# A change to a kernel

A Trainium2 kernel in raw Bass. Each change is traced through the code before it is run; then its result is given, and at the end why.

## The inputs

From the reference program:

~~~python
kernel_name = 'mk_vit_tower_d1_tok_img1024_r4_2ecd1b'
~~~

The reference program's inputs, by name, type and shape:

~~~text
x: float32 [32, 96, 96, 3]
L0_tok_W_proj: float32 [256, 768]
L0_tok_b_proj: float32 [256]
L0_tok_pos_emb: float32 [36, 256]
L0_attn_Wq: float32 [256, 256]
L0_attn_Wk: float32 [256, 256]
L0_attn_Wv: float32 [256, 256]
L0_attn_Wo: float32 [256, 256]
L0_ffn_gate_w: float32 [8, 256]
L0_ffn_w1: float32 [8, 256, 704]
L0_ffn_w2: float32 [8, 704, 256]
L0_ffn_w3: float32 [8, 256, 704]
L0_ffn_sw1: float32 [256, 384]
L0_ffn_sw2: float32 [384, 256]
L0_ffn_sw3: float32 [256, 384]
~~~

## The kernel

This version passes the check below. Parts that the changes do not touch are left out, as marked.

~~~python
from contextlib import ExitStack
import concourse.bass as bass
from concourse import mybir
F32 = mybir.dt.float32
F16 = mybir.dt.float16
I32 = mybir.dt.int32
U32 = mybir.dt.uint32
ALU = mybir.AluOpType
ACT = mybir.ActivationFunctionType
AX = mybir.AxisListType
P = 128
IMAGES, SIDE, CH, PATCH = 32, 96, 3, 16
PER_SIDE = SIDE // PATCH
SEQ = PER_SIDE * PER_SIDE
TOK = IMAGES * SEQ
D = 256
DC = D // P
PD = PATCH * PATCH * CH
PDC = PD // P
RUN = PATCH * CH
TILES = TOK // P
HEADS, HD = 16, 16
GIMG = 3
GT = GIMG * SEQ
GROUPS = -(-IMAGES // GIMG)
GPAD = GROUPS * GT
E, HID, SHID = 8, 704, 384
# ... lines 28 to 31 left out
BLOCKS = (2 * TOK + E * (P - 1)) // P
SLOTS = BLOCKS * P
W1, W3, W2, WEXP = 0, DC * HID, 2 * DC * HID, 2 * DC * HID + HC * D
ROW = D + E + 1
SW = 2 * DC * SHID + SHC * D
# ... lines 37 to 42 stand in the diff
    ctx = ExitStack()
    with ctx:
        def sb(name, shape, dt=F32):
            return ctx.enter_context(nc.sbuf_tensor(name, shape, dt))
# ... lines 47 to 49 left out
        acc = nc.dram_tensor("acc", [TOK + P, D], F32, kind="Internal").ap()
        experts = sb("experts", [P, E * 2 * WEXP], F16)
        early = experts[:, 6 * 2 * WEXP:].bitcast(F32)
        stage = sb("stage", [P, 2, STAGE])
        px = early[:, 0:3 * PD].rearrange("p (s d) -> p s d", s=3)
# ... lines 55 to 61 stand in the diff
        vaug = early[:, o:o + 2 * HEADS * (HD + 1)].rearrange("p (a h d) -> p a h d", a=2, h=HEADS)
# ... lines 63 to 81 stand in the diff
        xT = fw[:, o:o + D].bitcast(F16).rearrange("p (h c q) -> p h c q", h=2, c=DC); o += D
        gate = fw[:, o:o + HID]; o += HID
# ... lines 84 to 88 left out
        xh1 = early[:, free:free + 3 * D].rearrange("p (s d) -> p s d", s=3)
        bias_b = early[:, free + 3 * D:free + 4 * D]
        ident = sb("ident", [P, P])
        tri = sb("tri", [P, P])
        ones = sb("ones", [P, P])
        amask = sb("amask", [P, GT])
        gnat = xh2[0:E, 0, 0:D]
# ... lines 96 to 103 stand in the diff
        rstd = sb("rstd", [P, TILES])
        rz = sb("rz", [P, 2, HEADS])
# ... lines 106 to 129 left out
        meta = sb("meta", [P, BLOCKS, E + 1])
        wts = sb("wts", [P, BLOCKS])
# ... lines 132 to 145 stand in the diff
            s(n)
        xv = x.rearrange("b (hp ph) w c -> (b hp) ph (w c)", ph=PATCH).rearrange("(j g) ph q -> g j ph q", g=3)
        outv = out.rearrange("b s d -> (b s) d")
        accv = acc[0:TOK, :].rearrange("(j t w) d -> t w j d", t=TILES, w=2)
        block = ctx.enter_context(nc.Block())
        def load_patches(eng, G, W):
            for w in range(2):
                c = (2 * W + w) * RUN
                eng.dma_start(px[64 * w:64 * w + 64, W, :].rearrange("p (a r) -> p a r", a=PATCH),
                              xv[G, :, :, c:c + RUN]).then_inc(s(f"px_in{W}"), 16)
        def expert_chunk(e, c):
# ... lines 157 to 159 left out
            rows = w2[bass.ds(e, 1)]
# ... lines 161 to 191 left out
        def expert_hi(act, e, c):
            off, size, _ = expert_chunk(e, c)
            split_hi(act, expert_at(e, 0, off, size), size, c, arrived(e, c))
        def expert_lo(dve, e, c):
            off, size, _ = expert_chunk(e, c)
            n = e * 6 + c + (4 if isinstance(e, int) and e >= 6 else 0)
            split_lo(dve, expert_at(e, 1, off, size), expert_at(e, 0, off, size), size, c, n)
# ... lines 199 to 201 left out
                     (6 * 48 if c % 2 == 0 else 6 * 64) + 16 * (c // 2) + 16)
# ... lines 203 to 216 stand in the diff
                    sp.wait_ge(s("px_tr"), 3 * (G - 1) + W + 1)
                    load_patches(sp, G, W)
# ... lines 219 to 227 left out
            for c in range(4):
                load_chunk(sp, 6, c, 36 + c, shared_chunk(c)[2])
# ... lines 230 to 239 stand in the diff
                sp.dma_start(xblk[:, a, :], slots_x[bass.ds(b * P, P), 0:D]).then_inc(s(f"x_in{a}"), 16)
            load(0, 0)
            load(1, 1)
            with sp.Fori(0, (BLOCKS - 3) // 2) as i:
                for a in (0, 1):
                    sp.wait_ge(s("bx_tr"), 2 * i + a + 1)
                    load(2 * i + a + 2, a)
            sp.wait_ge(s("bx_tr"), BLOCKS - 2)
            load(BLOCKS - 1, 0)
            sp.wait_ge(s("acc_add"), 16 * BLOCKS)
            sp.dma_start(outv, acc[0:TOK, :]).then_inc(s("out_s"), 16)
            sp.wait_ge(s("out_s"), 16)
        @block.gpsimd
        def _(pool):
            n = [0]
            def step(ins):
                n[0] += 1
                ins.then_inc(s("pool_step"), 1)
                pool.wait_ge(s("pool_step"), n[0])
            nc.gpsimd.memset(ident[:, :], 0.0)
            nc.gpsimd.memset(tri[:, :], 1.0)
            nc.gpsimd.memset(ones[:, :], 1.0)
# ... lines 262 to 275 stand in the diff
            nc.gpsimd.affine_select(out=amask[0:GT, :].rearrange("p (i q) -> p i q", i=GIMG),
                                    in_=amask[0:GT, :].rearrange("p (i q) -> p i q", i=GIMG),
# ... lines 278 to 285 stand in the diff
                nc.gpsimd.memset(thr[:, t:t + 1], float(P * t))
# ... lines 287 to 312 stand in the diff
                for k in range(2):
                    pool.indirect_dma_start(slots_x, bass.IndirectOffsetOnAxis(slot[:, k, T:T + 1], 0),
                                            xh2[:, T, :], None).then_inc(s("scat"), 16)
            pool.wait_ge(s("acc_init"), 32 * TILES)
            pool.wait_ge(s("meta_in"), 16)
            for b in range(BLOCKS):
# ... lines 319 to 321 left out
                pool.indirect_dma_start(acc, bass.IndirectOffsetOnAxis(meta[:, b, E:E + 1].bitcast(I32), 0),
# ... lines 323 to 408 stand in the diff
                    act.wait_ge(s("lg_mm"), T - 1)
                b = bank[2 + T % 2][:, 0:D]
# ... lines 411 to 421 stand in the diff
            nc.scalar.activation(ex, ldiff, ACT.Exp).then_inc(s("ex_s"), 1)
            def g_act(T):
# ... lines 424 to 426 left out
                nc.scalar.activation(gate[:, 0:SHID], bank[2 * (T % 2)][:, 0:SHID], ACT.Silu,
                                     scale=1 / (XS * WS)).then_inc(s("g_act"), 1)
            def g_hi(T):
# ... lines 430 to 435 stand in the diff
                    g_act(T + 1)
                g_hi(T)
# ... lines 438 to 444 stand in the diff
            def silu(b):
                for i in range(2):
                    act.wait_ge(s(f"bg{i}"), b + 1)
                    nc.scalar.activation(gate[:, i * HALF:(i + 1) * HALF], bank[2 * i][:, 0:HALF], ACT.Silu,
                                         scale=1 / (XS * WS)).then_inc(s(f"ba{i}"), 1)
            def h_hi(b):
                act.wait_ge(s("bh_tr"), b + 1)
                nc.scalar.activation(hidT[:, 0, 0:4, :].rearrange("p c q -> p (c q)"), bank[4][:, :], ACT.Copy,
                                     scale=HS).then_inc(s("bh_hi"), 1)
# ... lines 454 to 506 stand in the diff
                    pr = probs[0:GT, a, 4 * r:4 * r + 4, :]
                    v.scalar_tensor_tensor(pr, pr, 1.0, amask[0:GT, :].unsqueeze(1).to_broadcast([GT, 4, GT]),
                                           ALU.add, ALU.mult).then_inc(s("a_rdy"), 1)
            def o_norm(g, a):
                dve.wait_ge(s("o_mm"), g + 1)
                ov = bank[6][0:GT, 0:HEADS * (HD + 1)].rearrange("p (h d) -> p h d", h=HEADS)
                v.tensor_scalar(zz[0:GT, a, :], ov[:, :, HD], 2 * ATT_EPS, None, ALU.add).then_inc(s("o_z"), 1)
                dve.wait_ge(s("o_z"), g + 1)
                v.reciprocal(rz[0:GT, a, :], zz[0:GT, a, :]).then_inc(s("o_r"), 1)
# ... lines 516 to 569 stand in the diff
            n = [0]
            def step(ins):
                n[0] += 1
                ins.then_inc(s("rt"), 1)
                dve.wait_ge(s("rt"), n[0])
# ... lines 575 to 650 left out
            def y_add(T):
# ... lines 652 to 668 left out
            def mul(b):
                for i in range(2):
                    dve.wait_ge(s(f"ba{i}"), b + 1)
# ... lines 672 to 678 stand in the diff
                                       ALU.subtract).then_inc(s("bx_lo"), 1)
            def y_ev(b, a, added):
# ... lines 681 to 683 left out
                v.tensor_scalar(ysb[:, a, :], bank[6][:, 0:D], wts[:, bass.ds(b, 1)], 1 / (HS * WS),
                                ALU.mult, ALU.mult).then_inc(s("by_ev"), 1)
            def h_lo(b):
                dve.wait_ge(s("bh_hi"), 2 * b + 1)
                v.scalar_tensor_tensor(hidT[:, 1, 0:4, :].rearrange("p c q -> p (c q)"), bank[4][:, :], HS,
                                       hidT[:, 0, 0:4, :].rearrange("p c q -> p (c q)"), ALU.mult, ALU.subtract)
                dve.wait_ge(s("bh_hi"), 2 * b + 2)
# ... lines 691 to 715 stand in the diff
        def _(pe):
            t = nc.tensor
            pe.wait_ge(s("consts"), 1)
# ... lines 719 to 791 stand in the diff
                for r in range(4):
                    pe.wait_ge(s("a_rdy"), 4 * g + r + 1)
                    for i in range(4):
                        h = 8 * (i // 2) + 2 * r + i % 2
# ... lines 796 to 830 stand in the diff
                for k in range(DC):
                    ins = t.transpose(bank[2 + T % 2][:, k * P:(k + 1) * P], xh2[:, T, k * P:(k + 1) * P], ident[:, :])
                ins.then_inc(s("x2_tr"), 1)
            def logits(T):
                pe.wait_ge(s("x2_f"), T + 1)
                for k in range(DC):
# ... lines 837 to 857 stand in the diff
                for i in range(2):
# ... lines 859 to 964 left out
~~~

## The check

Each version is built for the chip and then run in the instruction-level simulator with its race detector on. The run must end, and the outputs must be finite and agree with the reference within bounds. A version can fail by a data race, a semaphore race, a deadlock, NaN or inf, wrong values, a read of memory that it has not written, or a refusal by the build. The simulator fills memory that was never written with NaN and refuses most reads of bytes that still belong to an earlier tile. The race detector takes semaphore waits and drains, with what follows from them, as order. Queue order serves between TensorE's matmuls and transposes, except in the row-tile case below; on another engine it does not order a compute instruction's write after an earlier compute instruction's read, whatever the distance. It also counts as data races, when nothing orders them, two engines on one PSUM bank and 32-partition quadrant, reads included; two matmuls from different row tiles of one tiling mode into one bank and quadrant; and two Pool instructions in which different Q7 cores both read or both write the same 16 partitions, the cores being counted from each operand's start partition. A wait on an engine's compute instruction covers its earlier compute instructions. Most reads of SBUF or PSUM bytes last written under another tensor's name are refused, padding included.

## Change 1, to the kernel above

~~~diff
--- before.py
+++ after.py
@@ -37,6 +37,8 @@
 STAGE = 3 * D
 LAST_CHUNKS = 6
 WS, XS, HS = 256.0, 256.0, 16.0
+PS, AS = 64.0, 64.0
+QSCALE = HD ** -0.5 * AS / (XS * WS)
 LN_EPS = 1e-5
 ATT_EPS = 1e-6
 def vit_moe(nc, x, w_proj, b_proj, pos_emb, wq, wk, wv, wo, gate_w, w1, w2, w3, sw1, sw2, sw3, out):
@@ -55,7 +57,7 @@
         probs = early[:, 0:2 * HEADS * GT].rearrange("p (a h q) -> p a h q", a=2, h=HEADS)
         o = 2 * HEADS * GT
         wproj_nat = early[:, o:o + DC * PD].rearrange("p (c d) -> p c d", c=DC)
-        qk = early[:, o:o + 2 * 6 * GT].rearrange("p (a m q) -> p a m q", a=2, m=6)
+        qk = early[:, o:o + 2 * 6 * GT].bitcast(F16).rearrange("p (a h m q) -> p a h m q", a=2, h=2, m=6)
         o += DC * PD
         w_nat = early[:, o:o + 4 * DC * D].rearrange("p (m c d) -> p m c d", m=4, c=DC)
         o += 4 * DC * D
@@ -63,19 +65,18 @@
         o += 2 * HEADS * (HD + 1)
         onorm = early[:, o:o + 2 * D].rearrange("p (a d) -> p a d", a=2)
         o += 2 * D
-        xg = early[:, o:o + 2 * DC * GT].rearrange("p (a c q) -> p a c q", a=2, c=DC)
         shared_w = sb("shared_w", [P, 2, SW], F16)
         xa = sb("xa", [P, DC * GPAD])
-        x1T = xa[:, :].rearrange("p (c t) -> p c t", c=DC)
+        x1T = xa[:, :].bitcast(F16).rearrange("p (h c t) -> p h c t", h=2, c=DC)
         x2T = xa[:, 0:TILES * D].bitcast(F16).rearrange("p (t h c q) -> p t h c q", t=TILES, h=2, c=DC)
         hres = sb("hres", [P, TILES, D])
         xh2 = sb("xh2", [P, TILES, ROW])
         ob = sb("ob", [P, 3 * PD])
-        pxT = ob[:, :].rearrange("p (s c q) -> p s c q", s=3, c=PDC)
-        oT = ob[:, :].rearrange("p (c t w j) -> p c t w j", c=DC, t=TILES, w=2)
+        pxT = ob[:, 0:2 * PD].bitcast(F16).rearrange("p (s h q) -> p s h q", s=2, h=2)
+        oT = ob[:, :].bitcast(F16).rearrange("p (h c t j) -> p h c t j", h=2, c=DC, t=2 * TILES)
         fw = sb("fw", [P, PDC * D + 4 * DC * D])
-        wprojT = fw[:, 0:PDC * D].rearrange("p (c n) -> p c n", c=PDC)
-        wT = fw[:, PDC * D:].rearrange("p (m c n) -> p m c n", m=4, c=DC)
+        wprojT = fw[:, 0:PDC * D].bitcast(F16).rearrange("p (h q) -> p h q", h=2)
+        wT = fw[:, PDC * D:].bitcast(F16).rearrange("p (h m q) -> p h m q", h=2, m=4)
         o = 0
         x2f = fw[:, o:o + 2 * D].rearrange("p (a c q) -> p a c q", a=2, c=DC)
         xblk = fw[:, o:o + 2 * D].rearrange("p (a d) -> p a d", a=2); o += 2 * D
@@ -96,8 +97,8 @@
         gateT = sb("gateT", [P, DC, E])
         even = sb("even", [P, 1])
         odd = sb("odd", [P, 1])
+        one = sb("one", [P, 1])
         eps = sb("eps", [P, 1])
-        one = sb("one", [P, 1])
         stats = sb("stats", [P, TILES, 6])
         mv = sb("mv", [P, TILES, 2])
         std = sb("std", [P, TILES])
@@ -132,14 +133,15 @@
         slot = sb("slot", [P, 2, TILES], I32)
         blk = sb("blk", [P, BLOCKS], I32)
         bank = [ctx.enter_context(nc.psum_tensor(f"bank{i}", [P, 512], F32)) for i in range(8)]
+        OP = (0, 1, 5, 6)
         S = {}
         def s(name):
             if name not in S:
                 S[name] = sem(name)
             return S[name]
         for n in ("wproj_in w_in gate_in bias_in pos_in px_in0 px_in1 px_in2 stage_in0 stage_in1 w_hi w_lo zero_done "
-                  "pool_step consts w_tr w_ev px_tr ev_a ev_b h_mm h_res st ag sd rs xh x_tr x_ev xg_c "
-                  "qk_mm qk_ev v_mm v_ev s_mm sq a_rdy o_mm o_z o_r o_n oT_mm oT_ev "
+                  "pool_step consts w_tr fw_hi fw_lo gateT_s px_tr px_hi px_lo h_mm h_res st ag sd rs xh x_tr x_hi x_lo "
+                  "qk_mm qk_hi qk_lo v_mm v_ev s_mm sq a_rdy o_mm o_z o_r o_n oT_mm oT_hi oT_lo pad_z "
                   "op_mm op_res st2 ag2 sd2 rs2 xh2_s x2_tr x2_f x2_hi x2_lo lg_mm rt ex_s pre_mm sel_s slot_s blk_s "
                   "g_mm g_act g_mul g_tr g_hi g_lo y_mm y_add scat x_in0 x_in1 bx_tr bx_hi bx_lo bg0 bg1 ba0 ba1 bm meta_in "
                   "stage_z tok_i bh_tr bh_hi bh_lo by_mm by_ev acc_init acc_add out_s pb_add").split():
@@ -203,14 +205,16 @@
         def shared_lo(dve, c):
             off, size, _ = shared_chunk(c)
             split_lo(dve, shared_w[:, 1, off:off + size], shared_w[:, 0, off:off + size], size, c, 36 + c)
+        def x1_at(half, c, T):
+            return x1T[:, half, c, 0:TOK].rearrange("p (j t w) -> p t w j", t=TILES, w=2)[:, T]
+        def turned_o(c, nj):
+            return bank[7][:, c * GT:(c + 1) * GT].rearrange("p (j q) -> p q j", j=6)[:, :, 0:nj]
         @block.sync
         def _(sp):
             load_patches(sp, 0, 0)
             sp.dma_start(wproj_nat, w_proj.rearrange("(c p) d -> p c d", p=P)).then_inc(s("wproj_in"), 16)
             for W in range(1, 3):
                 load_patches(sp, 0, W)
-            for m, w in enumerate((wq, wk, wv, wo)):
-                sp.dma_start(w_nat[:, m], w.rearrange("(c p) d -> p c d", p=P)).then_inc(s("w_in"), 16)
             sp.wait_ge(s("stage_z"), 1)
             for G in range(1, 3):
                 for W in range(3):
@@ -230,10 +234,6 @@
             for e in range(6, 8):
                 for c in range(6):
                     load_expert_chunk(sp, e, c)
-            for T in range(TILES):
-                sp.wait_ge(s("y_add"), T + 1)
-                for w in range(2):
-                    sp.dma_start(accv[T, w], hres[64 * w:64 * w + 64, T, :]).then_inc(s("acc_init"), 16)
             sp.wait_ge(s("scat"), 16 * 2 * TILES)
             sp.dma_start(meta[:, :, :], slots_x.rearrange("(b p) d -> p b d", p=P)[:, :, D:ROW]).then_inc(s("meta_in"), 16)
             def load(b, a):
@@ -262,14 +262,14 @@
             nc.gpsimd.memset(one[:, :], 1.0)
             nc.gpsimd.memset(eps[:, :], LN_EPS)
             nc.gpsimd.memset(even[:, :], 0.0)
-            nc.gpsimd.memset(odd[:, :], HD ** -0.5)
+            nc.gpsimd.memset(odd[:, :], QSCALE)
             step(nc.gpsimd.memset(amask[:, :], 1.0))
             step(nc.gpsimd.affine_select(out=ident[:, :], in_=ident[:, :], compare_op=ALU.not_equal, fill=1.0,
                                          base=0, pattern=[[-1, P]], channel_multiplier=1))
             step(nc.gpsimd.affine_select(out=tri[:, :], in_=tri[:, :], compare_op=ALU.is_gt, fill=0.0,
                                          base=0, pattern=[[1, P]], channel_multiplier=-1))
             for r in range(4):
-                step(nc.gpsimd.memset(even[32 * r:32 * r + HD, :], HD ** -0.5))
+                step(nc.gpsimd.memset(even[32 * r:32 * r + HD, :], QSCALE))
                 step(nc.gpsimd.memset(odd[32 * r:32 * r + HD, :], 0.0))
             step(nc.gpsimd.affine_select(out=amask[0:GT, :], in_=amask[0:GT, :], compare_op=ALU.is_ge, fill=0.0,
                                          base=0, pattern=[[1, GT]], channel_multiplier=-1))
@@ -278,8 +278,13 @@
                                     compare_op=ALU.is_ge, fill=0.0, base=0,
                                     pattern=[[-SEQ, GIMG], [0, SEQ]], channel_multiplier=1).then_inc(s("consts"), 1)
             nc.gpsimd.memset(stage[:, :, :], 0.0).then_inc(s("stage_z"), 1)
-            nc.gpsimd.memset(x1T[:, :, TOK:GPAD], 0.0)
-            nc.gpsimd.memset(vaug[:, :, :, HD:HD + 1], 1.0)
+            for w in range(2):
+                for b in range(2):
+                    pool.dma_start(hres[64 * w + b:64 * w + 64:2, :, :],
+                                   pos_emb[18 * b + w:18 * b + 18:2, :].unsqueeze(0).to_broadcast([32, TILES, D])
+                                   ).then_inc(s("pos_in"), 16)
+            nc.gpsimd.memset(x1T[:, :, :, TOK:GPAD], 0.0).then_inc(s("pad_z"), 1)
+            nc.gpsimd.memset(vaug[:, :, :, HD:HD + 1], 1.0).then_inc(s("pad_z"), 1)
             for e in range(E):
                 nc.gpsimd.memset(rank[:, e:e + 1], float(E - e))
             for t in range(TILES):
@@ -287,26 +292,16 @@
             for b in range(BLOCKS):
                 nc.gpsimd.memset(bidx[:, b:b + 1], float(b))
             nc.gpsimd.iota(tokid[:, :], pattern=[[2, TILES]], base=0, channel_multiplier=18).then_inc(s("tok_i"), 1)
-            pool.wait_ge(s("w_tr"), 1)
+            pool.wait_ge(s("w_tr"), 4)
             step(nc.gpsimd.memset(xh2[:, :, :], 0.0))
             step(nc.gpsimd.iota(xh2[:, :, ROW - 1:ROW].bitcast(I32), pattern=[[0, TILES], [0, 1]], base=TOK,
                                 channel_multiplier=1))
+            pool.wait_ge(s("px_tr"), TILES)
             sv = slots_x.rearrange("(n p) d -> p n d", p=P)
             for a in range(0, BLOCKS, TILES):
                 k = min(TILES, BLOCKS - a)
                 pool.dma_start(sv[:, a:a + k, :], xh2[:, 0:k, :]).then_inc(s("zero_done"), 16)
             pool.dma_start(acc[TOK:TOK + P, :], xh2[:, 0, 0:D]).then_inc(s("zero_done"), 16)
-            def stage_group(g, a):
-                nc.gpsimd.tensor_copy(xg[:, a], x1T[:, :, bass.ds(g * GT, GT)]).then_inc(s("xg_c"), 1)
-            pool.wait_ge(s("x_ev"), TILES)
-            stage_group(0, 0)
-            stage_group(1, 1)
-            with pool.Fori(0, (GROUPS - 3) // 2) as i:
-                for a in (0, 1):
-                    pool.wait_ge(s("v_mm"), 2 * i + a + 1)
-                    stage_group(2 * i + a + 2, a)
-            pool.wait_ge(s("v_mm"), GROUPS - 2)
-            stage_group(GROUPS - 1, 0)
             pool.wait_ge(s("slot_s"), 1)
             pool.wait_ge(s("zero_done"), 64)
             for T in range(TILES):
@@ -323,86 +318,90 @@
                                         ysb[:, b % 2, :], None, compute_op=ALU.add).then_inc(s("acc_add"), 16)
         @block.scalar
         def _(act):
-            for w in range(2):
-                for G in range(3):
-                    for b in range(2):
-                        r0 = PER_SIDE * (3 * b + G) + w
-                        act.dma_start(hres[64 * w + b:64 * w + 64:2, 3 * G:3 * G + 3, :],
-                                       pos_emb[r0:r0 + 5:2, :].unsqueeze(0).to_broadcast([32, 3, D])
-                                       ).then_inc(s("pos_in"), 16)
-            act.dma_start(bias_b[:, :], b_proj.unsqueeze(0).to_broadcast([P, D])).then_inc(s("bias_in"), 16)
+            for m, w in enumerate((wq, wk, wv, wo)):
+                act.dma_start(w_nat[:, m], w.rearrange("(c p) d -> p c d", p=P)).then_inc(s("w_in"), 16)
             act.dma_start(gnat, gate_w).then_inc(s("gate_in"), 16)
+            act.dma_start(bias_b, b_proj.unsqueeze(0).to_broadcast([P, D])).then_inc(s("bias_in"), 16)
             act.wait_ge(s("w_tr"), 1)
             for i in range(3):
-                nc.scalar.copy(wprojT[:, 2 * i:2 * i + 2, :].rearrange("p c n -> p (c n)"), bank[i][:, :])
+                nc.scalar.activation(wprojT[:, 0, i * 512:(i + 1) * 512], bank[i][:, :], ACT.Copy,
+                                     scale=WS).then_inc(s("fw_hi"), 1)
+            def w_hi(m):
+                act.wait_ge(s("w_tr"), m + 2 if m < 2 else 4)
+                nc.scalar.activation(wT[:, 0, m], bank[3 + m][:, :], ACT.Copy, scale=WS).then_inc(s("fw_hi"), 1)
+            def px_hi(T):
+                act.wait_ge(s("px_tr"), T + 1)
+                b = 2 * (T % 2)
+                nc.scalar.activation(pxT[:, T % 2, 0, 0:512], bank[b][:, :], ACT.Copy, scale=PS).then_inc(s("px_hi"), 1)
+                nc.scalar.activation(pxT[:, T % 2, 0, 512:PD], bank[b + 1][:, 0:D], ACT.Copy, scale=PS).then_inc(s("px_hi"), 1)
+            def x_hi(T):
+                act.wait_ge(s("x_tr"), T + 1)
+                for c in range(DC):
+                    ins = nc.scalar.activation(x1_at(0, c, T), bank[6 + T % 2][:, c * P:(c + 1) * P].rearrange("p (w j) -> p w j", w=2),
+                                               ACT.Copy, scale=XS)
+                ins.then_inc(s("x_hi"), 1)
+            def std_dev(T, sfx):
+                act.wait_ge(s("ag" + sfx), T + 1)
+                nc.scalar.activation(std[:, T:T + 1], mv[:, T, 1:2], ACT.Sqrt, bias=eps[:, :]).then_inc(s("sd" + sfx), 1)
+            act.wait_ge(s("consts"), 1)
             for m in range(4):
-                nc.scalar.copy(wT[:, m].rearrange("p c n -> p (c n)"), bank[3 + m][:, :])
+                w_hi(m)
             nc.scalar.copy(gateT[:, :, :].rearrange("p c e -> p (c e)"),
-                           bank[7][:, 0:DC * E]).then_inc(s("w_ev"), 1)
-            def ev_a(T, sl):
-                act.wait_ge(s("px_tr"), T + 1)
-                nc.scalar.copy(pxT[:, sl, 0:4, :].rearrange("p c q -> p (c q)"), bank[2 * sl][:, :]).then_inc(s("ev_a"), 1)
-            def sd(T, sl):
-                act.wait_ge(s("ag"), T + 1)
-                nc.scalar.activation(std[:, sl:sl + 1], mv[:, sl, 1:2], ACT.Sqrt, bias=eps[:, :]).then_inc(s("sd"), 1)
-            def x_ev(T, sl):
-                act.wait_ge(s("x_tr"), T + 1)
-                dst = x1T[:, :, 0:TOK].rearrange("p c (j t w) -> p c t w j", t=TILES, w=2)
-                for c in range(DC):
-                    ins = nc.scalar.copy(dst[:, c, bass.ds(T, 1), :, :].rearrange("p t w j -> p (t w) j"),
-                                         bank[7][:, c * P:(c + 1) * P].rearrange("p (w j) -> p w j", w=2))
-                ins.then_inc(s("x_ev"), 1)
-            act.wait_ge(s("consts"), 1)
-            with act.Fori(0, 3) as G:
-                ev_a(3 * G, 0)
-                ev_a(3 * G + 1, 1)
-                sd(3 * G, 0)
-                ev_a(3 * G + 2, 2)
-                sd(3 * G + 1, 1)
-                x_ev(3 * G, 0)
-                sd(3 * G + 2, 2)
-                x_ev(3 * G + 1, 1)
-                x_ev(3 * G + 2, 2)
-            def qk_ev(g, a):
+                           bank[7][:, 0:DC * E]).then_inc(s("gateT_s"), 1)
+            px_hi(0)
+            px_hi(1)
+            for T in range(TILES + 1):
+                if T:
+                    x_hi(T - 1)
+                if T < TILES:
+                    std_dev(T, "")
+                if T + 2 < TILES:
+                    px_hi(T + 2)
+                if T in (4, 5, 6, 7, 8, 9):
+                    expert_hi(act, 0, T - 4)
+            def v_ev(g, a):
+                act.wait_ge(s("v_mm"), g + 1)
+                nc.scalar.activation(vaug[0:GT, a, :, 0:HD], bank[1][0:GT, 0:D].rearrange("p (h d) -> p h d", h=HEADS),
+                                     ACT.Copy, scale=1 / (XS * WS)).then_inc(s("v_ev"), 1)
+            def qk_hi(g, a):
                 act.wait_ge(s("qk_mm"), g + 1)
                 b = bank[0][:, 0:4 * GT].rearrange("p (m q) -> p m q", m=4)
-                nc.scalar.activation(qk[:, a, 0:2, :], b[:, 0:2, :], ACT.Copy, scale=even[:, :])
-                nc.scalar.activation(qk[:, a, 2:4, :], b[:, 0:2, :], ACT.Copy, scale=odd[:, :])
-                nc.scalar.copy(qk[:, a, 4:6, :], b[:, 2:4, :]).then_inc(s("qk_ev"), 1)
+                nc.scalar.activation(qk[:, a, 0, 0:2, :], b[:, 0:2, :], ACT.Copy, scale=even[:, :])
+                nc.scalar.activation(qk[:, a, 0, 2:4, :], b[:, 0:2, :], ACT.Copy, scale=odd[:, :])
+                nc.scalar.activation(qk[:, a, 0, 4:6, :], b[:, 2:4, :], ACT.Copy,
+                                     scale=AS / (XS * WS)).then_inc(s("qk_hi"), 1)
             def squares(g, a):
                 for r in range(4):
                     act.wait_ge(s("s_mm"), 4 * g + r + 1)
                     nc.scalar.activation(probs[0:GT, a, 4 * r:4 * r + 4, :],
                                          bank[2 + r][0:GT, 0:4 * GT].rearrange("p (h q) -> p h q", h=4),
-                                         ACT.Square, bias=one[0:GT, :]).then_inc(s("sq"), 1)
-            def oT_ev(g, nj):
+                                         ACT.Square, bias=one[0:GT, :], scale=1 / (AS * AS)).then_inc(s("sq"), 1)
+            def oT_hi(g, nj):
                 act.wait_ge(s("oT_mm"), g + 1)
                 for c in range(DC):
-                    src = bank[7][:, c * GT:(c + 1) * GT].rearrange("p (j q) -> p q j", j=6)
-                    ins = nc.scalar.copy(oT[:, c, :, :, bass.ds(6 * g, nj)].rearrange("p t w j -> p (t w) j"),
-                                         src[:, :, 0:nj])
-                ins.then_inc(s("oT_ev"), 1)
+                    ins = nc.scalar.activation(oT[:, 0, c, :, bass.ds(6 * g, nj)], turned_o(c, nj), ACT.Copy, scale=AS)
+                ins.then_inc(s("oT_hi"), 1)
             def attend(g, a, e, chunks, first=False, last=False):
                 squares(g, a)
+                if not last:
+                    qk_hi(g + 1, 1 - a)
+                    v_ev(g + 1, 1 - a)
                 if not first:
-                    oT_ev(g - 1, 6)
-                if not last:
-                    qk_ev(g + 1, 1 - a)
+                    oT_hi(g - 1, 6)
                 for c in chunks:
                     expert_hi(act, e, c)
-            for c in range(3):
-                expert_hi(act, 0, c)
-            qk_ev(0, 0)
-            attend(0, 0, 0, range(3, 6), first=True)
+            act.wait_ge(s("pad_z"), 2)
+            qk_hi(0, 0)
+            v_ev(0, 0)
+            attend(0, 0, 0, (), first=True)
             with act.Fori(0, 4) as i:
                 attend(2 * i + 1, 1, i + 1, range(0, 3))
                 attend(2 * i + 2, 0, i + 1, range(3, 6))
             attend(9, 1, 5, range(0, 3))
-            attend(10, 0, 5, range(3, 6), last=True)
-            oT_ev(GROUPS - 1, 64 - 6 * (GROUPS - 1))
-            def sd2(T):
-                act.wait_ge(s("ag2"), T + 1)
-                nc.scalar.activation(std[:, T:T + 1], mv[:, T, 1:2], ACT.Sqrt, bias=eps[:, :]).then_inc(s("sd2"), 1)
+            attend(10, 0, 5, range(3, 4), last=True)
+            oT_hi(GROUPS - 1, 64 - 6 * (GROUPS - 1))
+            for c in range(4, 6):
+                expert_hi(act, 5, c)
             def x2_ev(T):
                 act.wait_ge(s("x2_tr"), T + 1)
                 if T >= 2:
@@ -411,11 +410,11 @@
                 nc.scalar.copy(x2f[:, T % 2].rearrange("p c q -> p (c q)"), b).then_inc(s("x2_f"), 1)
                 nc.scalar.activation(x2T[:, T, 0].rearrange("p c q -> p (c q)"), b, ACT.Copy,
                                      scale=XS).then_inc(s("x2_hi"), 1)
-            sd2(0)
-            for T in range(TILES):
-                if T + 1 < TILES:
-                    sd2(T + 1)
-                x2_ev(T)
+            for T in range(TILES + 1):
+                if T < TILES:
+                    std_dev(T, "2")
+                if T:
+                    x2_ev(T - 1)
                 if T % 2 == 0 and T < 8:
                     shared_hi(act, T // 2)
             act.wait_ge(s("rt"), 2)
@@ -430,6 +429,10 @@
                 act.wait_ge(s("g_tr"), T + 1)
                 nc.scalar.activation(hidT[:, 0, 0:SHC, :].rearrange("p c q -> p (c q)"), bank[6][:, 0:SHID],
                                      ACT.Copy, scale=HS).then_inc(s("g_hi"), 1)
+            def acc_init(T):
+                act.wait_ge(s("y_add"), T + 1)
+                for w in range(2):
+                    act.dma_start(accv[T, w], hres[64 * w:64 * w + 64, T, :]).then_inc(s("acc_init"), 16)
             g_act(0)
             for T in range(TILES):
                 if T + 1 < TILES:
@@ -438,7 +441,11 @@
                 if T < 6:
                     for c in (2 * T, 2 * T + 1):
                         expert_hi(act, 6 + c // 6, c % 6)
-            def x_hi(b):
+                if T >= 2:
+                    acc_init(T - 2)
+            acc_init(TILES - 2)
+            acc_init(TILES - 1)
+            def bx_hi(b):
                 act.wait_ge(s("bx_tr"), b + 1)
                 nc.scalar.activation(xT[:, 0].rearrange("p c q -> p (c q)"), bank[7][:, 0:D], ACT.Copy,
                                      scale=XS).then_inc(s("bx_hi"), 1)
@@ -454,53 +461,77 @@
                 nc.scalar.activation(hidT[:, 0, 4, :], bank[5][:, 0:P], ACT.Copy, scale=HS)
                 nc.scalar.activation(hidT[0:HLAST, 0, 5, :], bank[5][0:HLAST, P:2 * P], ACT.Copy,
                                      scale=HS).then_inc(s("bh_hi"), 1)
-            x_hi(0)
+            bx_hi(0)
             with act.Fori(0, BLOCKS - 1) as b:
                 silu(b)
-                x_hi(b + 1)
+                bx_hi(b + 1)
                 h_hi(b)
             silu(BLOCKS - 1)
             h_hi(BLOCKS - 1)
         @block.vector
         def _(dve):
             v = nc.vector
-            dve.wait_ge(s("pos_in"), 16 * 12)
+            for i in range(7):
+                dve.wait_ge(s("fw_hi"), i + 1)
+                hi, lo = ((wprojT[:, h, i * 512:(i + 1) * 512] if i < 3 else wT[:, h, i - 3]) for h in range(2))
+                v.scalar_tensor_tensor(lo, bank[i][:, :], WS, hi, ALU.mult, ALU.subtract).then_inc(s("fw_lo"), 1)
+            def px_lo(T):
+                b = 2 * (T % 2)
+                for i, (c0, c1) in enumerate(((0, 512), (512, PD))):
+                    dve.wait_ge(s("px_hi"), 2 * T + i + 1)
+                    ins = v.scalar_tensor_tensor(pxT[:, T % 2, 1, c0:c1], bank[b + i][:, 0:c1 - c0], PS,
+                                                 pxT[:, T % 2, 0, c0:c1], ALU.mult, ALU.subtract)
+                ins.then_inc(s("px_lo"), 1)
+            def ln_stats(T, sfx, res, mm, psum, scale):
+                h = hres[:, T, :]
+                dve.wait_ge(s(mm), T + 1)
+                v.scalar_tensor_tensor(h, psum, scale, h, ALU.mult, ALU.add).then_inc(s(res), 1)
+                dve.wait_ge(s(res), T + 1)
+                v.bn_stats(stats[:, T, :], h).then_inc(s("st" + sfx), 1)
+                dve.wait_ge(s("st" + sfx), T + 1)
+                v.bn_aggr(mv[:, T, :], stats[:, T, :]).then_inc(s("ag" + sfx), 1)
+            def ln_apply(T, sfx, xh, dst):
+                dve.wait_ge(s("sd" + sfx), T + 1)
+                v.reciprocal(rstd[:, T:T + 1], std[:, T:T + 1]).then_inc(s("rs" + sfx), 1)
+                dve.wait_ge(s("rs" + sfx), T + 1)
+                v.tensor_scalar(dst, hres[:, T, :], mv[:, T, 0:1], rstd[:, T:T + 1], ALU.subtract,
+                                ALU.mult).then_inc(s(xh), 1)
+            def x_lo(T):
+                dve.wait_ge(s("x_hi"), T + 1)
+                for c in range(DC):
+                    ins = v.scalar_tensor_tensor(x1_at(1, c, T), bank[6 + T % 2][:, c * P:(c + 1) * P].rearrange("p (w j) -> p w j", w=2),
+                                                 XS, x1_at(0, c, T), ALU.mult, ALU.subtract)
+                ins.then_inc(s("x_lo"), 1)
+            px_lo(0)
+            px_lo(1)
+            dve.wait_ge(s("pos_in"), 16 * 4)
             dve.wait_ge(s("bias_in"), 16)
-            v.tensor_tensor(hres[:, :, :], hres[:, :, :], bias_b[:, :].unsqueeze(1).to_broadcast([P, TILES, D]),
-                            ALU.add).then_inc(s("pb_add"), 1)
-            dve.wait_ge(s("pb_add"), 1)
-            def ev_b(T, sl):
-                dve.wait_ge(s("px_tr"), T + 1)
-                v.tensor_copy(pxT[:, sl, 4:6, :].rearrange("p c q -> p (c q)"),
-                              bank[2 * sl + 1][:, 0:D]).then_inc(s("ev_b"), 1)
-            def residual(T, sl):
-                dve.wait_ge(s("h_mm"), T + 1)
-                h = hres[:, bass.ds(T, 1), :].rearrange("p t d -> p (t d)")
-                v.tensor_tensor(h, h, bank[6][:, 0:D], ALU.add).then_inc(s("h_res"), 1)
-                dve.wait_ge(s("h_res"), T + 1)
-                v.bn_stats(stats[:, sl, :], h).then_inc(s("st"), 1)
-                dve.wait_ge(s("st"), T + 1)
-                v.bn_aggr(mv[:, sl, :], stats[:, sl, :]).then_inc(s("ag"), 1)
-            def norm(T, sl):
-                dve.wait_ge(s("sd"), T + 1)
-                v.reciprocal(rstd[:, sl:sl + 1], std[:, sl:sl + 1]).then_inc(s("rs"), 1)
-                dve.wait_ge(s("rs"), T + 1)
-                v.tensor_scalar(xh1[:, sl, :], hres[:, bass.ds(T, 1), :].rearrange("p t d -> p (t d)"),
-                                mv[:, sl, 0:1], rstd[:, sl:sl + 1], ALU.subtract, ALU.mult).then_inc(s("xh"), 1)
-            for G in range(3):
-                ev_b(3 * G, 0)
-                ev_b(3 * G + 1, 1)
-                residual(3 * G, 0)
-                ev_b(3 * G + 2, 2)
-                norm(3 * G, 0)
-                residual(3 * G + 1, 1)
-                norm(3 * G + 1, 1)
-                residual(3 * G + 2, 2)
-                norm(3 * G + 2, 2)
-            def v_ev(g, a):
-                dve.wait_ge(s("v_mm"), g + 1)
-                v.tensor_copy(vaug[0:GT, a, :, 0:HD],
-                              bank[1][0:GT, 0:D].rearrange("p (h d) -> p h d", h=HEADS)).then_inc(s("v_ev"), 1)
+            for T in range(TILES):
+                v.tensor_tensor(hres[:, T, :], hres[:, T, :], bias_b, ALU.add).then_inc(s("pb_add"), 1)
+                dve.wait_ge(s("pb_add"), T + 1)
+                ln_stats(T, "", "h_res", "h_mm", bank[4 + T % 2][:, 0:D], 1 / (PS * WS))
+                if T:
+                    x_lo(T - 1)
+                ln_apply(T, "", "xh", xh1[:, T % 3, :])
+                if T + 2 < TILES:
+                    px_lo(T + 2)
+                if T >= 4:
+                    expert_lo(dve, 0, T - 4)
+            x_lo(TILES - 1)
+            expert_lo(dve, 0, 5)
+            def qk_lo(g, a):
+                dve.wait_ge(s("qk_hi"), g + 1)
+                b = bank[0][:, 0:4 * GT].rearrange("p (m q) -> p m q", m=4)
+                for m, scale in enumerate((even[:, :], odd[:, :], AS / (XS * WS))):
+                    ins = v.scalar_tensor_tensor(qk[:, a, 1, 2 * m:2 * m + 2, :], b[:, 2 * (m // 2):2 * (m // 2) + 2, :],
+                                                 scale, qk[:, a, 0, 2 * m:2 * m + 2, :], ALU.mult, ALU.subtract)
+                ins.then_inc(s("qk_lo"), 1)
+            def oT_lo(g, nj):
+                dve.wait_ge(s("oT_hi"), g + 1)
+                for c in range(DC):
+                    at = [oT[:, h, c, :, bass.ds(6 * g, nj)] for h in range(2)]
+                    ins = v.scalar_tensor_tensor(at[1], turned_o(c, nj), AS, at[0], ALU.mult, ALU.subtract)
+                ins.then_inc(s("oT_lo"), 1)
             def masked(g, a):
                 for r in range(4):
                     dve.wait_ge(s("sq"), 4 * g + r + 1)
@@ -516,54 +547,41 @@
                 dve.wait_ge(s("o_r"), g + 1)
                 v.tensor_tensor(onorm[0:GT, a, :].rearrange("p (h d) -> p h d", h=HEADS), ov[:, :, 0:HD],
                                 rz[0:GT, a, :].unsqueeze(2).to_broadcast([GT, HEADS, HD]), ALU.mult).then_inc(s("o_n"), 1)
-            def attend(g, a, e, chunks, last=False):
+            def attend(g, a, e, chunks, first=False, last=False):
                 masked(g, a)
                 if not last:
-                    v_ev(g + 1, 1 - a)
-                o_norm(g, a)
+                    qk_lo(g + 1, 1 - a)
+                if not first:
+                    oT_lo(g - 1, 6)
                 for c in chunks:
                     expert_lo(dve, e, c)
+                o_norm(g, a)
             dve.wait_ge(s("consts"), 1)
-            for c in range(3):
-                expert_lo(dve, 0, c)
-            v_ev(0, 0)
-            attend(0, 0, 0, range(3, 6))
+            qk_lo(0, 0)
+            attend(0, 0, 0, (), first=True)
             with dve.Fori(0, 4) as i:
                 attend(2 * i + 1, 1, i + 1, range(0, 3))
                 attend(2 * i + 2, 0, i + 1, range(3, 6))
             attend(9, 1, 5, range(0, 3))
-            attend(10, 0, 5, range(3, 6), last=True)
+            attend(10, 0, 5, range(3, 4), last=True)
+            oT_lo(GROUPS - 1, 64 - 6 * (GROUPS - 1))
             dve.wait_ge(s("zero_done"), 64)
             dve.wait_ge(s("tok_i"), 1)
             v.tensor_scalar(tokid[64:P, :], tokid[64:P, :], 18 * 64 - 1, None, ALU.subtract).then_inc(s("tok_i"), 1)
             dve.wait_ge(s("tok_i"), 2)
             v.tensor_copy(xh2[:, :, ROW - 1].bitcast(I32), tokid[:, :])
-            def residual2(T):
-                dve.wait_ge(s("op_mm"), T + 1)
-                h = hres[:, T, :]
-                v.tensor_tensor(h, h, bank[T % 2][:, 0:D], ALU.add).then_inc(s("op_res"), 1)
-                dve.wait_ge(s("op_res"), T + 1)
-                v.bn_stats(stats[:, T, :], h).then_inc(s("st2"), 1)
-                dve.wait_ge(s("st2"), T + 1)
-                v.bn_aggr(mv[:, T, :], stats[:, T, :]).then_inc(s("ag2"), 1)
-            def norm2(T):
-                dve.wait_ge(s("sd2"), T + 1)
-                v.reciprocal(rstd[:, T:T + 1], std[:, T:T + 1]).then_inc(s("rs2"), 1)
-                dve.wait_ge(s("rs2"), T + 1)
-                v.tensor_scalar(xh2[:, T, 0:D], hres[:, T, :], mv[:, T, 0:1], rstd[:, T:T + 1],
-                                ALU.subtract, ALU.mult).then_inc(s("xh2_s"), 1)
             def x2_lo(T):
                 dve.wait_ge(s("x2_hi"), T + 1)
                 v.scalar_tensor_tensor(x2T[:, T, 1].rearrange("p c q -> p (c q)"), bank[2 + T % 2][:, 0:D], XS,
                                        x2T[:, T, 0].rearrange("p c q -> p (c q)"), ALU.mult,
                                        ALU.subtract).then_inc(s("x2_lo"), 1)
-            residual2(0)
             for T in range(TILES):
-                if T + 1 < TILES:
-                    residual2(T + 1)
-                norm2(T)
+                ln_stats(T, "2", "op_res", "op_mm", bank[OP[T % 4]][:, 0:D], 1 / (AS * WS))
                 if T:
                     x2_lo(T - 1)
+                if T < 2:
+                    expert_lo(dve, 5, 4 + T)
+                ln_apply(T, "2", "xh2_s", xh2[:, T, 0:D])
                 if T % 2 == 1 and T < 8:
                     shared_lo(dve, T // 2)
             x2_lo(TILES - 1)
@@ -672,7 +690,7 @@
                     ins = v.scalar_tensor_tensor(hid[:, i * HALF:(i + 1) * HALF], bank[2 * i + 1][:, 0:HALF],
                                                  1 / (XS * WS), gate[:, i * HALF:(i + 1) * HALF], ALU.mult, ALU.mult)
                 ins.then_inc(s("bm"), 1)
-            def x_lo(b):
+            def bx_lo(b):
                 dve.wait_ge(s("bx_hi"), b + 1)
                 v.scalar_tensor_tensor(xT[:, 1].rearrange("p c q -> p (c q)"), bank[7][:, 0:D], XS,
                                        xT[:, 0].rearrange("p c q -> p (c q)"), ALU.mult,
@@ -691,25 +709,25 @@
                 v.scalar_tensor_tensor(hidT[:, 1, 4, :], bank[5][:, 0:P], HS, hidT[:, 0, 4, :], ALU.mult, ALU.subtract)
                 v.scalar_tensor_tensor(hidT[0:HLAST, 1, 5, :], bank[5][0:HLAST, P:2 * P], HS, hidT[0:HLAST, 0, 5, :],
                                        ALU.mult, ALU.subtract).then_inc(s("bh_lo"), 1)
-            x_lo(0)
+            bx_lo(0)
             for b in range(3):
                 mul(b)
+                bx_lo(b + 1)
                 if b:
                     y_ev(b - 1, (b - 1) % 2, None)
-                x_lo(b + 1)
                 h_lo(b)
             with dve.Fori(0, (BLOCKS - 5) // 2) as i:
                 for a in (0, 1):
                     b = 2 * i + a + 3
                     mul(b)
+                    bx_lo(b + 1)
                     y_ev(b - 1, a, 16 * (2 * i + a) + 16)
-                    x_lo(b + 1)
                     h_lo(b)
             for b in range(BLOCKS - 2, BLOCKS):
                 mul(b)
+                if b + 1 < BLOCKS:
+                    bx_lo(b + 1)
                 y_ev(b - 1, (b - 1) % 2, 16 * (b - 2))
-                if b + 1 < BLOCKS:
-                    x_lo(b + 1)
                 h_lo(b)
             y_ev(BLOCKS - 1, 0, 16 * (BLOCKS - 2))
         @block.tensor
@@ -719,73 +737,88 @@
             pe.wait_ge(s("wproj_in"), 16)
             for c in range(DC):
                 for k in range(PDC):
-                    t.transpose(bank[k // 2][:, (k % 2) * D + c * P:(k % 2) * D + (c + 1) * P],
-                                wproj_nat[:, c, k * P:(k + 1) * P], ident[:, :])
-            pe.wait_ge(s("w_in"), 64)
+                    ins = t.transpose(bank[k // 2][:, (k % 2) * D + c * P:(k % 2) * D + (c + 1) * P],
+                                      wproj_nat[:, c, k * P:(k + 1) * P], ident[:, :])
+            ins.then_inc(s("w_tr"), 1)
             for m in range(4):
+                if m < 2:
+                    pe.wait_ge(s("w_in"), 64)
                 for c in range(DC):
                     for k in range(DC):
-                        t.transpose(bank[3 + m][:, k * D + c * P:k * D + (c + 1) * P],
-                                    w_nat[:, m, c, k * P:(k + 1) * P], ident[:, :])
+                        ins = t.transpose(bank[3 + m][:, k * D + c * P:k * D + (c + 1) * P],
+                                          w_nat[:, m, c, k * P:(k + 1) * P], ident[:, :])
+                if m < 2:
+                    ins.then_inc(s("w_tr"), 1)
             pe.wait_ge(s("gate_in"), 16)
             for k in range(DC):
                 ins = t.transpose(bank[7][:, k * E:(k + 1) * E], gnat[:, k * P:(k + 1) * P], ident[0:E, 0:E])
             ins.then_inc(s("w_tr"), 1)
-            pe.wait_ge(s("w_ev"), 1)
-            def tr(G, sl):
-                pe.wait_ge(s(f"px_in{sl}"), 32 * G + 32)
+            def passes(psum, stat, hi, lo, first, last):
+                t.matmul(psum, stat(0), lo, start=first, stop=False)
+                t.matmul(psum, stat(0), hi, start=False, stop=False)
+                return t.matmul(psum, stat(1), hi, start=False, stop=last)
+            def tr(T):
+                pe.wait_ge(s(f"px_in{T % 3}"), 32 * (T // 3) + 32)
+                if T < 2:
+                    pe.wait_ge(s("fw_lo"), 2 * T + 2 if T == 0 else 4)
                 for k in range(PDC):
-                    ins = t.transpose(bank[2 * sl + k // 4][:, (k % 4) * P:(k % 4 + 1) * P],
-                                      px[:, sl, k * P:(k + 1) * P], ident[:, :])
+                    ins = t.transpose(bank[2 * (T % 2) + k // 4][:, (k % 4) * P:(k % 4 + 1) * P],
+                                      px[:, T % 3, k * P:(k + 1) * P], ident[:, :])
                 ins.then_inc(s("px_tr"), 1)
-            def mm(T, sl):
-                pe.wait_ge(s("ev_a"), T + 1)
-                pe.wait_ge(s("ev_b"), T + 1)
-                if sl:
-                    pe.wait_ge(s("h_res"), T)
+            def mm(T):
+                pe.wait_ge(s("px_lo"), T + 1)
+                if T < 2:
+                    pe.wait_ge(s("fw_lo"), 7)
+                else:
+                    pe.wait_ge(s("h_res"), T - 1)
                 for k in range(PDC):
-                    ins = t.matmul(bank[6][:, 0:D], pxT[:, sl, k, :], wprojT[:, k, :], start=(k == 0), stop=(k == PDC - 1))
+                    ins = passes(bank[4 + T % 2][:, 0:D], lambda h: pxT[:, T % 2, h, k * P:(k + 1) * P],
+                                 wprojT[:, 0, k * D:(k + 1) * D], wprojT[:, 1, k * D:(k + 1) * D], k == 0, k == PDC - 1)
                 ins.then_inc(s("h_mm"), 1)
-            def xt(T, sl):
+            def xt(T):
                 pe.wait_ge(s("xh"), T + 1)
-                if sl:
-                    pe.wait_ge(s("x_ev"), T)
+                if T < 2:
+                    pe.wait_ge(s("gateT_s"), 1)
+                else:
+                    pe.wait_ge(s("x_lo"), T - 1)
                 for k in range(DC):
-                    ins = t.transpose(bank[7][:, k * P:(k + 1) * P], xh1[:, sl, k * P:(k + 1) * P], ident[:, :])
+                    ins = t.transpose(bank[6 + T % 2][:, k * P:(k + 1) * P], xh1[:, T % 3, k * P:(k + 1) * P], ident[:, :])
                 ins.then_inc(s("x_tr"), 1)
-            with pe.Fori(0, 3) as G:
-                tr(G, 0)
-                tr(G, 1)
-                mm(3 * G, 0)
-                tr(G, 2)
-                mm(3 * G + 1, 1)
-                xt(3 * G, 0)
-                mm(3 * G + 2, 2)
-                xt(3 * G + 1, 1)
-                xt(3 * G + 2, 2)
+            tr(0)
+            tr(1)
+            for T in range(TILES):
+                mm(T)
+                if T + 2 < TILES:
+                    tr(T + 2)
+                if T:
+                    xt(T - 1)
+            xt(TILES - 1)
+            pe.wait_ge(s("x_lo"), TILES)
+            pe.wait_ge(s("pad_z"), 2)
             def project(g, a, first=False):
-                pe.wait_ge(s("xg_c"), g + 1)
+                x = [[x1T[:, h, k, bass.ds(g * GT, GT)] for k in range(DC)] for h in range(2)]
                 for m in range(2):
                     for c in range(DC):
                         for k in range(DC):
-                            ins = t.matmul(bank[0][:, (2 * m + c) * GT:(2 * m + c + 1) * GT],
-                                           wT[:, m, k, c * P:(c + 1) * P], xg[:, a, k, :],
-                                           start=(k == 0), stop=(k == DC - 1))
+                            at = k * D + c * P
+                            ins = passes(bank[0][:, (2 * m + c) * GT:(2 * m + c + 1) * GT],
+                                         lambda h: wT[:, h, m, at:at + P], x[0][k], x[1][k], k == 0, k == DC - 1)
                 ins.then_inc(s("qk_mm"), 1)
                 if not first:
                     pe.wait_ge(s("v_ev"), g)
                 for k in range(DC):
-                    ins = t.matmul(bank[1][0:GT, 0:D], xg[:, a, k, :], wT[:, 2, k, :], start=(k == 0), stop=(k == DC - 1))
+                    ins = passes(bank[1][0:GT, 0:D], lambda h: x[h][k], wT[:, 0, 2, k * D:(k + 1) * D],
+                                 wT[:, 1, 2, k * D:(k + 1) * D], k == 0, k == DC - 1)
                 ins.then_inc(s("v_mm"), 1)
             def scores(g, a):
-                pe.wait_ge(s("qk_ev"), g + 1)
+                pe.wait_ge(s("qk_lo"), g + 1)
                 for r in range(4):
+                    rows = slice(32 * r, 32 * r + 32)
                     for c in range(DC):
                         for par in range(2):
-                            h = 2 * c + par
-                            ins = t.matmul(bank[2 + r][0:GT, h * GT:(h + 1) * GT],
-                                           qk[32 * r:32 * r + 32, a, 4 + c, :],
-                                           qk[32 * r:32 * r + 32, a, 2 * par + c, :], start=True, stop=True)
+                            n = 2 * c + par
+                            ins = passes(bank[2 + r][0:GT, n * GT:(n + 1) * GT], lambda h: qk[rows, a, h, 4 + c, :],
+                                         qk[rows, a, 0, 2 * par + c, :], qk[rows, a, 1, 2 * par + c, :], True, True)
                     ins.then_inc(s("s_mm"), 1)
             def values(g, a):
                 pe.wait_ge(s("v_ev"), g + 1)
@@ -796,35 +829,38 @@
                         ins = t.matmul(bank[6][0:GT, h * (HD + 1):(h + 1) * (HD + 1)], probs[0:GT, a, 4 * r + i, :],
                                        vaug[0:GT, a, h, :], start=True, stop=True)
                 ins.then_inc(s("o_mm"), 1)
-            def turn_o(g, a):
+            def turn_o(g, a, first=False):
                 pe.wait_ge(s("o_n"), g + 1)
+                if not first:
+                    pe.wait_ge(s("oT_lo"), g)
                 for k in range(DC):
                     ins = t.transpose(bank[7][:, k * GT:(k + 1) * GT], onorm[0:GT, a, k * P:(k + 1) * P],
                                       ident[0:GT, 0:GT])
                 ins.then_inc(s("oT_mm"), 1)
-            def attend(g, a, first=False, last=False):
+            def attend(g, a, first=False, last=False, second=False):
                 scores(g, a)
                 if not first:
-                    turn_o(g - 1, 1 - a)
+                    turn_o(g - 1, 1 - a, first=second)
                 if not last:
                     project(g + 1, 1 - a)
                 values(g, a)
             project(0, 0, first=True)
             attend(0, 0, first=True)
-            with pe.Fori(0, 4) as i:
+            attend(1, 1, second=True)
+            attend(2, 0)
+            with pe.Fori(1, 4) as i:
                 attend(2 * i + 1, 1)
                 attend(2 * i + 2, 0)
             attend(9, 1)
             attend(10, 0, last=True)
-            pe.wait_ge(s("oT_ev"), 10)
             turn_o(10, 0)
-            pe.wait_ge(s("oT_ev"), GROUPS)
+            pe.wait_ge(s("oT_lo"), GROUPS)
             def oproj(T):
-                if T >= 2:
-                    pe.wait_ge(s("op_res"), T - 1)
+                if T >= 4:
+                    pe.wait_ge(s("op_res"), T - 3)
                 for k in range(DC):
-                    ins = t.matmul(bank[T % 2][:, 0:D], oT[:, k, T, :, :].rearrange("p w j -> p (w j)"), wT[:, 3, k, :],
-                                   start=(k == 0), stop=(k == DC - 1))
+                    ins = passes(bank[OP[T % 4]][:, 0:D], lambda h: oT[:, h, k, 2 * T:2 * T + 2, :].rearrange("p w j -> p (w j)"),
+                                 wT[:, 0, 3, k * D:(k + 1) * D], wT[:, 1, 3, k * D:(k + 1) * D], k == 0, k == DC - 1)
                 ins.then_inc(s("op_mm"), 1)
             def x2t(T):
                 pe.wait_ge(s("xh2_s"), T + 1)
@@ -837,21 +873,17 @@
                     ins = t.matmul(bank[4][:, T * E:(T + 1) * E], x2f[:, T % 2, k, :], gateT[:, k, :],
                                    start=(k == 0), stop=(k == DC - 1))
                 ins.then_inc(s("lg_mm"), 1)
-            oproj(0)
-            oproj(1)
+            for T in range(4):
+                oproj(T)
             for T in range(TILES):
                 if T >= 2:
                     pe.wait_ge(s("x2_lo"), T - 1)
                 x2t(T)
-                if T + 2 < TILES:
-                    oproj(T + 2)
+                if T + 4 < TILES:
+                    oproj(T + 4)
                 if T:
                     logits(T - 1)
             logits(TILES - 1)
-            def passes(psum, stat, hi, lo, first, last):
-                t.matmul(psum, stat(0), lo, start=first, stop=False)
-                t.matmul(psum, stat(0), hi, start=False, stop=False)
-                return t.matmul(psum, stat(1), hi, start=False, stop=last)
             def s_up(T):
                 if T >= 2:
                     pe.wait_ge(s("g_mul"), T - 1)
~~~

### Trace

1. The hunks, in the diff's order.
- Constants: PS, AS, QSCALE are added.
- Layout: qk, pxT, oT, wprojT, wT, x1T become F16 hi/lo pairs; xg goes; `one` moves.
- Semaphores: fw_hi, fw_lo, gateT_s, px_hi, px_lo, x_hi, x_lo, qk_hi, qk_lo, oT_hi, oT_lo and pad_z come in; OP = (0, 1, 5, 6).
- Helpers x1_at and turned_o.
- SP: weight loads and acc_init leave the queue.
- Pool: QSCALE fills, pos_emb DMAs, pad_z, `w_tr` wait 4, no staging.
- ScalarE: weight loads, hi parts, v_ev, acc_init.
- VectorE: lo parts, per-tile LayerNorm, bx_lo ahead of y_ev.
- TensorE: three-pass matmuls, patch banks 0-3, product banks 4-5, turn banks 6-7, dynamic x1T slices, four oproj banks.

2. Shapes. pxT: 2·768 F32 are 3072 F16 = 2·2·768. oT: 2304 F32 are 4608 F16 = 2·2·18·64. wprojT: 1536 F32 give 2·1536. wT: 2048 F32 give 2·4·512. x1T: 2·1188 F32 give 2·2·1188. qk: 1296 F32 give 2·2·6·108. All close. Whether `free` depended on xg stands in left-out lines, so its offset is not guessed.

3. Weights. wproj raises `w_tr` to 1, m=0 to 2, m=1 to 3, and the gate to 4 after m=2,3. `w_hi` waits `m + 2 if m < 2 else 4`: 2, 3, 4, 4. VectorE reads bank i after `fw_hi` i+1, so both engines never read one bank at once. The gate still lies in xh2 when Pool clears it? `pool.wait_ge(s("w_tr"), 4)` covers the gate transposes.

4. Patch banks. tr(0) writes 0,1 after fw_lo 2; tr(1) writes 2,3 after 4; mm(0) writes 4 after 7. xt(0) writes 6 after that same wait, xt(1) writes 7 after `gateT_s` 1. Middle trip T=4: mm(4) waits px_lo 5 and h_res 3, which frees bank 4 from tile 2; tr(6) reuses banks 0,1 after px_lo 5, whose producer waited for both px_hi reads of tile 4. Can px_hi(6) overwrite pxT slot 0 under mm(4)? It waits px_tr 7, and tr(6) is issued behind mm(4); the Trainium skill's TensorE page states that matmuls complete in program order.

5. x banks and xh1. xt(4) waits x_lo 3, freeing bank 6 from tile 2. ln_apply(4) writes xh1 slot 1, read by xt(1): x_lo(3) just before waited x_hi 4, hence x_tr 4. The last, xt(8), waits x_lo 7. Ordered.

6. Circular waits in the embedding? At T, VectorE does ln_stats(T), then x_lo(T-1), needing x_hi(T-1), needing xt(T-1), which TensorE issues after mm(T) and tr(T+2). mm(T) needs px_lo(T), done two trips earlier. ScalarE does x_hi(T-1), then std_dev(T), and VectorE needs the latter only after x_lo. No cycle.

7. pos_emb. The old row for tile 3G+k was 6(3b+G)+w+2k; the new one is 18b+w+2T, nine rows for each of w, b. Four DMAs give 64, and `dve.wait_ge(s("pos_in"), 16 * 4)` takes the full count. Each tile then adds bias and waits pb_add T+1 before its in-place residual.

8. Attention banks. Bank 0: project(g+2) follows scores(g+1), which waited qk_lo g+2, itself behind qk_hi. Bank 1: project(g) waits v_ev g. Banks 2-5: values(g) waits a_rdy through 4g+4 before scores(g+1). Bank 6: turn_o(g-1) waits o_n g before values(g). Bank 7: turn_o(g) waits oT_lo g; turn_o(0) has no predecessor beyond x_lo 9, already waited. `pe.Fori(1, 4)` runs groups 3 to 8 after 1 and 2 by hand. Each three-pass chain closes before the next `start` in that bank, so the bank-wide bit clearing that the Trainium skill's PSUM page describes loses no partial sum. Each row tile keeps its own bank in scores.

9. SBUF in attention. qk[1-a] is rewritten after qk_mm g+2, and project(g+1) follows scores(g-1). vaug[1-a] likewise follows values(g-1) through v_mm. The pads: TensorE and ScalarE both wait pad_z 2, and the memset covers both halves and columns 1152 to 1187. The direct read `x1T[:, h, k, bass.ds(g * GT, GT)]` comes after `pe.wait_ge(s("x_lo"), TILES)`; its largest end is 10·108+108 = 1188, in bounds, with 216-byte steps, aligned for F16. Lambdas are called inside `passes`, so late binding does no harm.

10. Cycle in attention? In trip g ScalarE does squares(g), qk_hi(g+1), v_ev(g+1), oT_hi(g-1), three chunks. VectorE does masked(g), qk_lo(g+1), oT_lo(g-1), chunks, o_norm(g). The third hi chunk may need the first lo chunk through the two stage slots; VectorE reaches it without o_norm(g). turn_o(g-1) needs o_norm(g-1), not o_norm(g). Closed. Chunk order matches on both engines: expert 0 in the embedding, (5,3) in group 10, then (5,4), (5,5), then shared. shared_hi(0) may need lo(5,4), which VectorE does before ln_apply(0), after ln_stats(0). No loop.

11. Scales. Scores hold AS² s; Square takes 1/(AS·AS) and bias 1. QSCALE removes XS·WS and applies HD^-0.5·AS. v_ev removes XS·WS, oproj 1/(AS·WS), patches 1/(PS·WS). The lost lo·lo term is about 2^-22 relative. Normalised x times 256 is far below the F16 limit.

12. oT columns. turned_o gives [18, nj]; the last group has nj = 4, j = 60 to 63. oproj reads 2T:2T+2 as w·64+j, matching hres. oT overlays pxT, but oT_hi waits oT_mm, after mm(8).

13. oproj banks. Banks 0, 1, 5, 6 are free by qk_lo 11, v_ev 11, a_rdy 44 and o_n 11. oproj(4) waits op_res 1; oproj(8) waits 5. x2t keeps 2,3 and logits bank 4. x2t(8) waits xh2_s 9, so every op_res read precedes the shared phase.

14. acc_init moved. SP no longer waits y_add; what protects xblk, which overlays x2f? The scat wait stands on Pool's slot_s wait, and slots come from routing on the logits. The routing lines are left out, but slots need every logit. Eighteen DMAs give 288, Pool's `32 * TILES`. ScalarE waits only for y_add two tiles back; VectorE's order there is left out.

15. bx_lo before y_ev. A cycle needs TensorE to wait by_ev(b-1) before bx_tr(b+1). Those lines are left out; the printed order shows no cycle.

16. Forecast: no fault found in the printed lines. The riskiest new access is TensorE's dynamic read of x1T in place of xg, closed by the x_lo and pad_z waits. The residue is the left-out shared and expert loops. A pass is expected.

Verdict before the run: it passes the check (chance of passing: 82 in 100).

### Result

The version passed the check.

## Why change 1 passed

A near version deadlocked:

~~~text
DeadlockException: Deadlock detected!
simulate(): machine quiescent with 29 timeline(s) still parked — deadlock:
  core 0 I-1024: parked on SemWait { wait: SyncWait { sync_type: semaphore, id: 104, ant_name: Some("pos_in"), wait_mode: sem_ge_imm, wait_value: Some(192), wait_reg: None }, receive_overhead_ns: 11 }
  core 0 I-2014: parked on SemWait { wait: SyncWait { sync_type: semaphore, id: 117, ant_name: Some("fw_lo"), wait_mode: sem_ge_imm, wait_value: Some(2), wait_reg: None }, receive_overhead_ns: 29 }
[cut]
~~~

From that version to this one:

~~~diff
--- before.py
+++ after.py
@@ -472,9 +472,4 @@
         def _(dve):
             v = nc.vector
-            dve.wait_ge(s("pos_in"), 16 * 12)
-            dve.wait_ge(s("bias_in"), 16)
-            v.tensor_tensor(hres[:, :, :], hres[:, :, :], bias_b[:, :].unsqueeze(1).to_broadcast([P, TILES, D]),
-                            ALU.add).then_inc(s("pb_add"), 1)
-            dve.wait_ge(s("pb_add"), 1)
             for i in range(7):
                 dve.wait_ge(s("fw_hi"), i + 1)
~~~

The most fragile point is the new position-embedding count. The change replaces twelve DMAs on ScalarE's queue with four on Pool's, over `w` and `b` in `range(2)`, each adding 16. So `pos_in` ends at 64, and the kept line `dve.wait_ge(s("pos_in"), 16 * 4)` asks exactly that. It also stands after the `fw_lo` loop and `px_lo(0)`, `px_lo(1)`, so VectorE can finish the weights first.

The near version still opened VectorE with `dve.wait_ge(s("pos_in"), 16 * 12)`. The message prints that wait parked at 192, a value 64 can never meet. The loop raising `fw_lo` lies behind it. The second parked wait, `fw_lo` at 2, matches TensorE's `tr(0)`, likely a consequence: TensorE starves, and the other parked timelines likely follow.

The rule comes from code and message: a wait for more than all increments give never passes.

The removed lines also added the bias to all of `hres` and raised `pb_add` once. Had the wait been met, the per-tile loop would likely have added it again (not run). In the old kernel the same wait was safe because twelve DMAs gave 192.

Other risks close on printed lines: `pe.wait_ge(s("x_lo"), TILES)` before the direct `x1T` slices, and `px_lo`, `h_res` and `x_lo` for the bank pairs.

On a chip. No chip run of this version is shown, and a pass in the simulator leaves that open.

The trace in hindsight. The forecast was right. Step 7 decided it for the place where the near version broke: four DMAs, 64, `16 * 4`, then the bias once per tile. Recounted, the shapes of step 2, the `w_tr` values 2, 3, 4, 4 of step 3, the waits of steps 4, 5 and 13, the end 1188 of step 9 and the 288 of step 14 all hold.

Step 7 did not ask whether an old wait for 192 was left anywhere. Step 2's `free` offset, step 10's stage slots, step 14's routing order and step 15's `by_ev` wait rested on left-out lines. The pass settles these doubts for the checker, on the simulated run only.

To carry over. When a change splits one semaphore's DMAs differently or moves them to another queue, recount the total of all increments and compare it with each wait on that name, and check that the old consumer block is gone where a new one repeats its work.
